# The scatter of expert outputs from GpSimd into the per-choice DRAM buffer of the mixture-of-experts stage

A Trainium2 kernel in raw Bass, reviewed for correctness before it was run.

## The reference

~~~python
import numpy as np
import jax
import jax.numpy as jnp
def _softmax(x, axis=-1):
    return jax.nn.softmax(x, axis=axis)
def _gelu(x):
    return jax.nn.gelu(x, approximate=True)
def _silu(x):
    return jax.nn.silu(x)
def _sigmoid(x):
    return jax.nn.sigmoid(x)
def _layernorm(x, axis=-1, eps=1e-05):
    m = jnp.mean(x, axis=axis, keepdims=True)
    v = jnp.var(x, axis=axis, keepdims=True)
    return (x - m) / jnp.sqrt(v + eps)
def _scatter_add(tgt, idx, src, axis=0):
    return tgt.at[idx].add(src)
def _segment_sum(src, seg, n):
    return jax.ops.segment_sum(src, seg, n)
kernel_name = 'mk_decoder_preln_d1_seqx_r8_63ef2a'
def setup_inputs(seed: int=0):
    np.random.seed(seed)
    _w = jnp.asarray
    def _rec_inputs():
        import jax
        import jax.numpy as jnp
        _rk = jax.random.key(seed)
        x = 7.22e-05 + 1 * jax.random.normal(jax.random.fold_in(_rk, 1), (16, 256, 128), jnp.float32)
        _lenS = 256 - jax.random.randint(jax.random.fold_in(_rk, 7), (16,), 0, max(1, 256 // 4) + 1, jnp.int32)
        _lenS2 = 64 - jax.random.randint(jax.random.fold_in(_rk, 8), (16,), 0, max(1, 64 // 4) + 1, jnp.int32)
        _ctx_1024P = jax.random.normal(jax.random.fold_in(_rk, 11), (16, 16, 128), jnp.float32)
        _ctx_1024c = jax.random.dirichlet(jax.random.fold_in(_rk, 511), 0.3 * jnp.ones((16,), jnp.float32), (16, 64))
        _ctx_1024t = jnp.einsum('bsk,bkd->bsd', _ctx_1024c, _ctx_1024P)
        _ctx_1024t = _ctx_1024t * jax.lax.rsqrt(jnp.mean(jnp.square(_ctx_1024t)) + 1e-12) * 0.953939
        ctx_1024 = 4.13588e-05 + 0.999923 * (_ctx_1024t + 0.3 * jax.random.normal(jax.random.fold_in(_rk, 611), (16, 64, 128), jnp.float32))
        _validS = jnp.arange(256)[None, :] < _lenS[:, None]
        _validS2 = jnp.arange(64)[None, :] < _lenS2[:, None]
        _causal = jnp.tril(jnp.ones((256, 256), dtype=bool))
        mask_1x1xSxS2_ik0 = jnp.where(jnp.broadcast_to(_validS2[0:1, None, None, :], (1, 1, 256, 64)), 0, 1).astype(jnp.int32)
        return (x, ctx_1024, mask_1x1xSxS2_ik0)
    x, ctx_1024, mask_1x1xSxS2_ik0 = _rec_inputs()
    def _L0_attn_setup():
        import jax, jax.numpy as jnp
        import numpy as np
        from jax import lax
        D_MODEL = 128
        D_INNER = 256
        D_STATE = 16
        D_CONV = 4
        DT_RANK = 64
        B, L = (2, 256)
        LN_EPS = 1e-05
        def _layernorm(x, g, b):
            mu = jnp.mean(x, axis=-1, keepdims=True)
            var = jnp.mean(jnp.square(x - mu), axis=-1, keepdims=True)
            return (x - mu) * lax.rsqrt(var + LN_EPS) * g + b
        def _selective_scan(x_h, dt, Bm, Cm, A):
            b = x_h.shape[0]
            xs = (jnp.swapaxes(x_h, 0, 1), jnp.swapaxes(dt, 0, 1), jnp.swapaxes(Bm, 0, 1), jnp.swapaxes(Cm, 0, 1))
            h0 = jnp.zeros((b, D_INNER, D_STATE), x_h.dtype)
            def step(ht, inp):
                x_t, dt_t, B_t, C_t = inp
                dA = jnp.exp(dt_t[..., None] * A)
                dB = dt_t[..., None] * B_t[:, None, :]
                ht = dA * ht + dB * x_t[..., None]
                y_t = jnp.sum(ht * C_t[:, None, :], axis=-1)
                return (ht, y_t)
            _, ys = lax.scan(step, h0, xs)
            return jnp.swapaxes(ys, 0, 1)
        key = jax.random.key(seed)
        ks = jax.random.split(key, 10)
        s = 0.02
        x = jax.random.normal(ks[0], (B, L, D_MODEL), dtype=jnp.float32)
        ln_g = jnp.ones((D_MODEL,), jnp.float32)
        ln_b = jnp.zeros((D_MODEL,), jnp.float32)
        W_in = jax.random.normal(ks[1], (2 * D_INNER, D_MODEL)) * s
        W_x = jax.random.normal(ks[2], (DT_RANK + 2 * D_STATE, D_INNER)) * s
        W_dt = jax.random.normal(ks[3], (D_INNER, DT_RANK)) * s
        b_dt = jax.random.normal(ks[4], (D_INNER,)) * s
        W_out = jax.random.normal(ks[5], (D_MODEL, D_INNER)) * s
        conv_w = jax.random.normal(ks[6], (D_INNER, 1, D_CONV)) * s
        conv_b = jnp.zeros((D_INNER,), jnp.float32)
        A_log = jnp.log(jnp.tile(jnp.arange(1, D_STATE + 1, dtype=jnp.float32), (D_INNER, 1)))
        D_param = jnp.ones((D_INNER,), jnp.float32)
        alpha = jnp.full((1,), 0.5, jnp.float32)
        return dict(x=x, ln_g=ln_g, ln_b=ln_b, W_in=W_in, W_x=W_x, W_dt=W_dt, b_dt=b_dt, W_out=W_out, conv_w=conv_w, conv_b=conv_b, A_log=A_log, D_param=D_param, alpha=alpha)
    _L0_attn_all = _L0_attn_setup()
    _L0_attn_in = {k: v for k, v in _L0_attn_all.items() if k in ('ln_g', 'ln_b', 'W_in', 'W_x', 'W_dt', 'b_dt', 'W_out', 'conv_w', 'conv_b', 'A_log', 'D_param', 'alpha')}
    del _L0_attn_all
    def _L0_xattn_setup():
        import jax, jax.numpy as jnp
        import numpy as np
        D_MODEL = 128
        N_HEAD = 16
        BATCH = 4
        SEQ = 256
        key = jax.random.key(seed)
        ks = jax.random.split(key, 12)
        s = 1.0 / np.sqrt(D_MODEL)
        inp = {'q': jax.random.normal(ks[0], (BATCH, SEQ, D_MODEL), jnp.float32), 'k': jax.random.normal(ks[1], (BATCH, SEQ, D_MODEL), jnp.float32), 'v': jax.random.normal(ks[2], (BATCH, SEQ, D_MODEL), jnp.float32), 'mask': jnp.tril(jnp.ones((SEQ, SEQ), jnp.int32))[None, None, :, :], 'w_q': jax.random.normal(ks[3], (D_MODEL, D_MODEL), jnp.float32) * s, 'b_q': jax.random.normal(ks[4], (D_MODEL,), jnp.float32) * s, 'w_k': jax.random.normal(ks[5], (D_MODEL, D_MODEL), jnp.float32) * s, 'b_k': jax.random.normal(ks[6], (D_MODEL,), jnp.float32) * s, 'w_v': jax.random.normal(ks[7], (D_MODEL, D_MODEL), jnp.float32) * s, 'b_v': jax.random.normal(ks[8], (D_MODEL,), jnp.float32) * s, 'w_o': jax.random.normal(ks[9], (D_MODEL, D_MODEL), jnp.float32) * s, 'b_o': jax.random.normal(ks[10], (D_MODEL,), jnp.float32) * s}
        return inp
    _L0_xattn_all = _L0_xattn_setup()
    _L0_xattn_in = {k: v for k, v in _L0_xattn_all.items() if k in ('w_q', 'b_q', 'w_k', 'b_k', 'w_v', 'b_v', 'w_o', 'b_o')}
    del _L0_xattn_all
    def _L0_ffn_setup():
        import jax, jax.numpy as jnp
        import numpy as np
        N_EMBD = 128
        N_EXPERTS = 8
        TOP_K = 2
        B, T = (4, 256)
        key = jax.random.key(seed)
        ks = jax.random.split(key, 8)
        C, E, H = (N_EMBD, N_EXPERTS, 4 * N_EMBD)
        s_in = 1.0 / np.sqrt(C)
        s_hid = 1.0 / np.sqrt(H)
        x = jax.random.normal(ks[0], (B, T, C), dtype=jnp.float32)
        W1 = jax.random.uniform(ks[1], (E, C, H), minval=-s_in, maxval=s_in, dtype=jnp.float32)
        b1 = jax.random.uniform(ks[2], (E, H), minval=-s_in, maxval=s_in, dtype=jnp.float32)
        W2 = jax.random.uniform(ks[3], (E, H, C), minval=-s_hid, maxval=s_hid, dtype=jnp.float32)
        b2 = jax.random.uniform(ks[4], (E, C), minval=-s_hid, maxval=s_hid, dtype=jnp.float32)
        Wg = jax.random.uniform(ks[5], (C, E), minval=-s_in, maxval=s_in, dtype=jnp.float32)
        bg = jax.random.uniform(ks[6], (E,), minval=-s_in, maxval=s_in, dtype=jnp.float32)
        return {'x': x, 'W1': W1, 'b1': b1, 'W2': W2, 'b2': b2, 'Wg': Wg, 'bg': bg}
    _L0_ffn_all = _L0_ffn_setup()
    _L0_ffn_in = {k: v for k, v in _L0_ffn_all.items() if k in ('W1', 'b1', 'W2', 'b2', 'Wg', 'bg')}
    del _L0_ffn_all
    return {'x': x, 'ctx_1024': ctx_1024, 'mask_1x1xSxS2_ik0': mask_1x1xSxS2_ik0, 'L0_attn_ln_g': _L0_attn_in['ln_g'], 'L0_attn_ln_b': _L0_attn_in['ln_b'], 'L0_attn_W_in': _L0_attn_in['W_in'], 'L0_attn_W_x': _L0_attn_in['W_x'], 'L0_attn_W_dt': _L0_attn_in['W_dt'], 'L0_attn_b_dt': _L0_attn_in['b_dt'], 'L0_attn_W_out': _L0_attn_in['W_out'], 'L0_attn_conv_w': _L0_attn_in['conv_w'], 'L0_attn_conv_b': _L0_attn_in['conv_b'], 'L0_attn_A_log': _L0_attn_in['A_log'], 'L0_attn_D_param': _L0_attn_in['D_param'], 'L0_attn_alpha': _L0_attn_in['alpha'], 'L0_xattn_w_q': _L0_xattn_in['w_q'], 'L0_xattn_b_q': _L0_xattn_in['b_q'], 'L0_xattn_w_k': _L0_xattn_in['w_k'], 'L0_xattn_b_k': _L0_xattn_in['b_k'], 'L0_xattn_w_v': _L0_xattn_in['w_v'], 'L0_xattn_b_v': _L0_xattn_in['b_v'], 'L0_xattn_w_o': _L0_xattn_in['w_o'], 'L0_xattn_b_o': _L0_xattn_in['b_o'], 'L0_ffn_W1': _L0_ffn_in['W1'], 'L0_ffn_b1': _L0_ffn_in['b1'], 'L0_ffn_W2': _L0_ffn_in['W2'], 'L0_ffn_b2': _L0_ffn_in['b2'], 'L0_ffn_Wg': _L0_ffn_in['Wg'], 'L0_ffn_bg': _L0_ffn_in['bg']}
def reference(x, ctx_1024, mask_1x1xSxS2_ik0, L0_attn_ln_g, L0_attn_ln_b, L0_attn_W_in, L0_attn_W_x, L0_attn_W_dt, L0_attn_b_dt, L0_attn_W_out, L0_attn_conv_w, L0_attn_conv_b, L0_attn_A_log, L0_attn_D_param, L0_attn_alpha, L0_xattn_w_q, L0_xattn_b_q, L0_xattn_w_k, L0_xattn_b_k, L0_xattn_w_v, L0_xattn_b_v, L0_xattn_w_o, L0_xattn_b_o, L0_ffn_W1, L0_ffn_b1, L0_ffn_W2, L0_ffn_b2, L0_ffn_Wg, L0_ffn_bg):
    import jax
    import jax.numpy as jnp
    def _L0_attn_ref(x, ln_g, ln_b, W_in, W_x, W_dt, b_dt, W_out, conv_w, conv_b, A_log, D_param, alpha):
        import jax, jax.numpy as jnp
        import numpy as np
        from jax import lax
        D_MODEL = 128
        D_INNER = 256
        D_STATE = 16
        D_CONV = 4
        DT_RANK = 64
        B, L = (2, 256)
        LN_EPS = 1e-05
        def _layernorm(x, g, b):
            mu = jnp.mean(x, axis=-1, keepdims=True)
            var = jnp.mean(jnp.square(x - mu), axis=-1, keepdims=True)
            return (x - mu) * lax.rsqrt(var + LN_EPS) * g + b
        def _selective_scan(x_h, dt, Bm, Cm, A):
            b = x_h.shape[0]
            xs = (jnp.swapaxes(x_h, 0, 1), jnp.swapaxes(dt, 0, 1), jnp.swapaxes(Bm, 0, 1), jnp.swapaxes(Cm, 0, 1))
            h0 = jnp.zeros((b, D_INNER, D_STATE), x_h.dtype)
            def step(ht, inp):
                x_t, dt_t, B_t, C_t = inp
                dA = jnp.exp(dt_t[..., None] * A)
                dB = dt_t[..., None] * B_t[:, None, :]
                ht = dA * ht + dB * x_t[..., None]
                y_t = jnp.sum(ht * C_t[:, None, :], axis=-1)
                return (ht, y_t)
            _, ys = lax.scan(step, h0, xs)
            return jnp.swapaxes(ys, 0, 1)
        residual = x
        h = _layernorm(x, ln_g, ln_b)
        x_and_res = h @ W_in.T
        x_h, res = jnp.split(x_and_res, [D_INNER], axis=-1)
        xc = jnp.swapaxes(x_h, 1, 2)
        xc = lax.conv_general_dilated(xc, conv_w, window_strides=(1,), padding=[(D_CONV - 1, 0)], dimension_numbers=('NCH', 'OIH', 'NCH'), feature_group_count=D_INNER)
        xc = xc + conv_b[None, :, None]
        x_h = jax.nn.silu(jnp.swapaxes(xc, 1, 2))
        x_dbl = x_h @ W_x.T
        dt, Bm, Cm = jnp.split(x_dbl, [DT_RANK, DT_RANK + D_STATE], axis=-1)
        dt = jax.nn.softplus(dt @ W_dt.T + b_dt)
        A = -jnp.exp(A_log)
        y = _selective_scan(x_h, dt, Bm, Cm, A) + x_h * D_param
        y = y * jax.nn.silu(res)
        out = y @ W_out.T
        return residual + alpha * out
    def _L0_xattn_ref(q, k, v, mask, w_q, b_q, w_k, b_k, w_v, b_v, w_o, b_o):
        import jax, jax.numpy as jnp
        import numpy as np
        D_MODEL = 128
        N_HEAD = 16
        BATCH = 4
        SEQ = 256
        batch, q_len, d_model = q.shape
        k_len = k.shape[1]
        n_d = d_model // N_HEAD
        qh = (q @ w_q.T + b_q).reshape(batch, q_len, N_HEAD, n_d).transpose(0, 2, 1, 3)
        kh = (k @ w_k.T + b_k).reshape(batch, k_len, N_HEAD, n_d).transpose(0, 2, 1, 3)
        vh = (v @ w_v.T + b_v).reshape(batch, k_len, N_HEAD, n_d).transpose(0, 2, 1, 3)
        score = jnp.einsum('bhqd,bhkd->bhqk', qh, kh) / jnp.sqrt(jnp.float32(n_d))
        score = jnp.where(mask == 0, jnp.float32(-1000000000.0), score)
        attn = jax.nn.softmax(score, axis=-1)
        out = jnp.einsum('bhqk,bhkd->bhqd', attn, vh)
        out = out.transpose(0, 2, 1, 3).reshape(batch, q_len, d_model)
        return out @ w_o.T + b_o
    def _L0_ffn_ref(x, W1, b1, W2, b2, Wg, bg):
        import jax, jax.numpy as jnp
        import numpy as np
        N_EMBD = 128
        N_EXPERTS = 8
        TOP_K = 2
        B, T = (4, 256)
        gate_scores = jax.nn.softmax(jnp.einsum('btc,ce->bte', x, Wg) + bg, axis=-1)
        h = jax.nn.relu(jnp.einsum('btc,ech->bteh', x, W1) + b1)
        expert_out = jnp.einsum('bteh,ehc->btec', h, W2) + b2
        topk_scores, topk_idx = jax.lax.top_k(gate_scores, TOP_K)
        top_probs = jax.nn.softmax(topk_scores, axis=-1)
        sel = jnp.take_along_axis(expert_out, topk_idx[..., None], axis=2)
        out = jnp.sum(sel * top_probs[..., None], axis=2)
        return out
    x = x + _L0_attn_ref(_layernorm(x, axis=-1), L0_attn_ln_g, L0_attn_ln_b, L0_attn_W_in, L0_attn_W_x, L0_attn_W_dt, L0_attn_b_dt, L0_attn_W_out, L0_attn_conv_w, L0_attn_conv_b, L0_attn_A_log, L0_attn_D_param, L0_attn_alpha)
    x = x + _L0_xattn_ref(_layernorm(x, axis=-1), ctx_1024, ctx_1024, mask_1x1xSxS2_ik0, L0_xattn_w_q, L0_xattn_b_q, L0_xattn_w_k, L0_xattn_b_k, L0_xattn_w_v, L0_xattn_b_v, L0_xattn_w_o, L0_xattn_b_o)
    x = x + _L0_ffn_ref(_layernorm(x, axis=-1), L0_ffn_W1, L0_ffn_b1, L0_ffn_W2, L0_ffn_b2, L0_ffn_Wg, L0_ffn_bg)
    return x
_drawn_inputs = setup_inputs
def setup_inputs(seed=0):
    import zlib
    import numpy as np
    out = dict(_drawn_inputs(seed))
    spreads = {'L0_attn_ln_g': (1.0, 0.6),
     'L0_attn_ln_b': (0.0, 0.8),
     'L0_attn_conv_b': (0.0, 0.8),
     'L0_attn_D_param': (1.0, 0.6)}
    factors = {'L0_attn_W_in': 8.0,
     'L0_attn_W_x': 8.0,
     'L0_attn_W_dt': 8.0,
     'L0_attn_b_dt': 8.0,
     'L0_attn_W_out': 8.0,
     'L0_attn_conv_w': 8.0,
     'L0_attn_A_log': 8.0,
     'L0_xattn_b_q': 27.968,
     'L0_xattn_b_k': 200.0,
     'L0_ffn_b1': 200.0,
     'L0_ffn_b2': 200.0,
     'ctx_1024': 8.0,
     'L0_xattn_w_q': 8.0,
     'L0_xattn_w_k': 8.0,
     'L0_xattn_w_v': 8.0,
     'L0_xattn_b_v': 37.964,
     'L0_xattn_w_o': 8.0,
     'L0_xattn_b_o': 64.0,
     'L0_ffn_W1': 25.634,
     'L0_ffn_W2': 8.0,
     'L0_ffn_Wg': 8.0,
     'L0_ffn_bg': 64.0}
    for name, (base, spread) in spreads.items():
        noise = np.random.default_rng([zlib.crc32(name.encode()), seed]).standard_normal(out[name].shape)
        drawn = base * np.exp(spread * noise) if base else spread * noise
        out[name] = jnp.asarray(drawn.astype(out[name].dtype))
    for name, factor in factors.items():
        out[name] = (out[name] * factor).astype(out[name].dtype)
    return out
~~~

## The kernel before

This version passed the check below.

Parts that the change does not touch are left out, as marked.

~~~python
import concourse.bass as bass
from concourse import mybir
from contextlib import ExitStack
ALU = mybir.AluOpType
ACT = mybir.ActivationFunctionType
BF16 = mybir.dt.bfloat16
F32 = mybir.dt.float32
I32 = mybir.dt.int32
U32 = mybir.dt.uint32
AX = mybir.AxisListType
P = 128
BATCH, SEQ, D = 16, 256, 128
DI, NST, DTR, TAPS = 256, 16, 64, 4
KEYS, HEADS, HD = 64, 16, 8
EXPERTS, HID = 8, 512
NB = 2
TOK = NB * SEQ
NTT = TOK // P
ROUNDS = BATCH // NB
DT = DI // P
NC = 4
CHUNKS = NB * NST // NC
STEPS = CHUNKS * DT
RING = 4
LAG = 2
BCR = 4
HP = HEADS // 2
GW = 32
QT = SEQ // P
HC = HID // P
EPS = 1e-5
ROWS = BATCH * SEQ
GT = 2
GROUP = GT * P
SPARE = EXPERTS * GROUP
SPLIT = 6
NM, RS, ID, E0 = D, D + 1, D + 2, D + 3
ROW = D + 4
NOWHERE = 1 << 20
RINGS = 7
REC = 2 * HID + HC + D
YR = 4
FINAL = 4
EXP_LN = "natural_log_exp_and_others"
MASKED = -1e30
# ... lines 46 to 51 left out
PARTS = [Part(0, SPLIT, 0, 0)]
PARTS.append(Part(SPLIT, ROUNDS, EXPERTS * PARTS[0].region + SPARE, PARTS[0].groups))
GROUPS = PARTS[0].groups + PARTS[1].groups
BEFORE = 3
FINAL_AT = PARTS[1].group + 5
# ... lines 57 to 65 left out
def decoder(nc, x, ctx_in, mask, ln_g, ln_b, W_in, W_x, W_dt, b_dt, W_out, conv_w, conv_b, A_log, D_param,
            alpha, w_q, b_q, w_k, b_k, w_v, b_v, w_o, b_o, W1, b1, W2, b2, Wg, bg,
            c_ident, c_center, c_mean, c_pick, c_pickmax, c_blk, c_iota, out):
    with ExitStack() as es:
        def sb(name, shape, dt=F32):
            return es.enter_context(nc.sbuf_tensor(name, shape, dt))
        def ps(name, shape, dt=F32):
            return es.enter_context(nc.psum_tensor(name, shape, dt))
        def sem(name):
            return es.enter_context(nc.semaphore(name))
# ... lines 76 to 83 left out
        E = sb("E", [P, NB, HP, SEQ])
# ... lines 85 to 144 left out
        BC = sb("BC", [P, BCR, 2, NC, SEQ])
        bcd = nc.dram_tensor("bcd", (2, NB, 2, NST, SEQ), F32).ap()
# ... lines 147 to 151 left out
        KT = sb("KT", [P, NB, KEYS])
# ... lines 153 to 167 left out
        x2d = nc.dram_tensor("x2d", (ROUNDS, P, NTT, D), F32).ap()
# ... lines 169 to 200 left out
        xsd = nc.dram_tensor("xsd", (PARTS[1].base + EXPERTS * PARTS[1].region + SPARE, ROW), F32).ap()
        y2d = nc.dram_tensor("y2d", (2 * ROWS, D), F32).ap()
        recs = nc.dram_tensor("recs", (EXPERTS, P, REC), F32).ap()
# ... lines 204 to 212 left out
        xg = soft[:, 1, :].rearrange("p (a t) -> p a t", a=2)
        yr = prod[:, 0, :, :].rearrange("p n s -> p (n s)").rearrange("p (a i c) -> p a i c", a=YR, i=GT)
        late = sb("late", [P, 2, GT])
        back = sb("back", [P, RINGS, GT], I32)
# ... lines 217 to 219 left out
        U = Rp[:, 0:2, :, :].rearrange("p a n s -> p (a n) s")
        DTX = Rp[:, 2, :, :]
        mscratch = Rp[:, 0, :, :].rearrange("p n s -> p (n s)")[:, 0:NB * QT * HEADS].rearrange("p (t h) -> p t h", h=HEADS)
        Y = ps("Y", [P, DT, SEQ])
        Mb = ps("Mb", [P, DT, 512])
        M = [Mb[:, d, :] for d in range(DT)]
        T = [ps("T0", [P, 512]), ps("T1", [P, 512])]
# ... lines 227 to 303 left out
        s_acc = [sem(f"s_acc{i}") for i in range(FINAL)]
        s_y = [sem(f"s_y{i}") for i in range(YR)]
        s_wt = sem("s_wt")
        s_e = [sem(f"s_e{i}") for i in range(FINAL)]
# ... lines 308 to 316 left out
        FIRST = 16 * len(first_loads)
# ... lines 318 to 337 left out
        WALL = 16 * len(loads)
# ... lines 339 to 345 left out
        NTURN = len(turns)
        SCALED = DT * TAPS // 4 + 2 + DT
        MIXER = DT * TAPS // 4 + 2 + DT
        NPRE = 1 + DT * TAPS + 8
        block = es.enter_context(nc.Block())
        LASTS = 2 * STEPS
# ... lines 352 to 366 left out
        TRIO = ((0, 1), (4, 5)), ((2, 3), (6, 7))
# ... lines 368 to 374 left out
        def _(sp):
# ... lines 376 to 489 left out
            def scattered(groups):
                for i in range(YR):
                    sp.wait_ge(s_y[i], 16 * GT * len(range(i, groups, YR)))
            sp.wait_ge(s_rec, 16 * (2 + 2 * EXPERTS))
            sp.wait_ge(s_tab, 1)
# ... lines 495 to 533 left out
        def _(pe):
# ... lines 535 to 585 left out
            def direct(r, b):
                for d in range(DT):
                    mm(Y[:, d, :], diagD[:, d, :], xh[:, r % 2, d, b * SEQ:(b + 1) * SEQ], start=False, stop=False, skip_group_check=True)
            def steps_in(r):
                pe.wait_ge(Aa.sem, Aa.at("xd", r))
# ... lines 591 to 602 left out
            def mixer_out(r):
                pe.wait_ge(s_xres, r + 1)
                mm(T[0][:, :], ident[:, :], xres[:, r % 2, :], stop=False)
                pe.wait_ge(s_gy, NB * (r + 1))
                for d in range(DT):
                    m = mm(T[0][:, :], woutT[:, d, :], gy[:, d, :], start=False, stop=d == DT - 1)
                m.then_inc(s_wo, 1)
            def turn_contexts(n):
# ... lines 611 to 636 left out
            def scores(r, i):
# ... lines 638 to 640 left out
                for h in range(2):
# ... lines 642 to 645 left out
                    rows = slice(64 * h, 64 * h + 64)
                    mm(T[h][:, :], qT[rows, b, t * P:(t + 1) * P], Kbd[rows, b, 8 * h:8 * h + 8, :], stop=False)
                for h in range(2):
                    mm(T[h][:, :], identb[:, :], mbias[:, t, :].unsqueeze(1).to_broadcast([P, 8, KEYS]), start=False).then_inc(Tp.sem, 1)
            def turn_max(r):
                pe.wait_ge(Tv.sem, Tv.at("me", r))
# ... lines 652 to 654 left out
            def scores_t(r, b, g):
                pe.wait_ge(Ta.sem, Ta.at(("m", "e00", "e01", "e10")[2 * b + g], r))
                for i in range(2):
                    for h in range(2):
                        hp, rows = TRIO[g][h][i], slice(64 * h, 64 * h + 64)
                        mm(T[h][:, i * SEQ:(i + 1) * SEQ], Kbd[rows, b, 2 * hp:2 * hp + 2, :], qT[rows, b, :],
                           start=i == 0, stop=False, skip_group_check=True)
                for i in range(2):
                    for h in range(2):
                        o, hp = T[h][:, i * SEQ:(i + 1) * SEQ], TRIO[g][h][i]
                        mm(o, selmax[:, hp, :], nmT[:, b * SEQ:(b + 1) * SEQ], start=False, stop=False, skip_group_check=True)
                        for t in range(QT):
                            m = mm(o[:, t * P:(t + 1) * P], mbias2[:, t, :, :], identb[:, :], start=False, stop=True,
                                   skip_group_check=True)
                m.then_inc(Tp.sem, 1)
# ... lines 670 to 679 left out
            def att_out(r):
                pe.wait_ge(Tv.sem, Tv.at("n", r))
                for t in range(NTT):
                    to, tok = T[1][:, t * P:(t + 1) * P], slice(t * P, (t + 1) * P)
                    mm(to, oT[:, tok], attT[:, 3, :], stop=False)
                    m = mm(to, x1T[:, r % 2, tok], ident[:, :], start=False)
                m.then_inc(Tp.sem, 1)
            def scores_e(r):
# ... lines 688 to 694 left out
                for t in range(NTT):
                    to, tok = Gates[part_of(r)][:, t * (EXPERTS + 1):(t + 1) * (EXPERTS + 1)], slice(t * P, (t + 1) * P)
                    mm(to, oT[:, tok], wowg[:, :], stop=False)
                    m = mm(to, x1T[:, r % 2, tok], cwg[:, :], start=False)
                m.then_inc(Fp.sem, 1)
            def places(r):
# ... lines 701 to 912 left out
        def _(act):
            A = act.activation
# ... lines 915 to 1161 left out
                    if k == 14:
                        copy_max(r - 1)
                    if k >= 14:
                        exps(r - 1, 0, k - 14)
            act.wait_ge(s_pre, 1)
            act.wait_ge(s_first, FIRST)
            copy_x(0)
            square_x(0)
            inverse_roots_x(0)
            scan_input(0)
            act.wait_ge(s_w, WALL)
            A(Aneg[:, :, :], alog[:, :, :], ACT.Exp).then_inc(s_prea, 1)
            def copy_weights(first, last):
                for i in range(first, last):
                    src, dst, rows, cols = turns[i]
                    act.wait_ge(s_tr, i + 1)
                    v = T[i % 2][0:cols, 0:src.shape[1] * rows].rearrange("p (n c) -> p n c", c=rows)
                    if i == SCALED:
                        A(dst, v, ACT.Copy, scale=alph[:, 0:1]).then_inc(s_tc, 1)
                    elif isinstance(dst, int):
                        A(wxT[:, dst, 0:DTR], v[:, 0, 0:DTR], ACT.Copy)
                        A(wxT[:, dst, DTR + 1:], v[:, 0, DTR:], ACT.Copy).then_inc(s_tc, 1)
                    else:
                        A(dst, v, ACT.Copy).then_inc(s_tc, 1)
            copy_weights(2, MIXER)
            first_half()
            act.wait_ge(s_pre, NPRE)
            decays(0, 0)
            decays(0, 1)
            decays(0, 2)
            copy_weights(MIXER, NTURN)
            def body(r, k):
                g = r * STEPS + k + 3
                if g < ROUNDS * STEPS:
                    decays(*divmod(g, STEPS))
                slot(r, k)
            rounds(body)
            lasts(drain, 0, BEFORE)
            def tile_in(j):
                act.wait_ge(s_tt, j + 1)
                if j >= 2:
                    act.wait_ge(s_ub, j - 1)
                A(xg[:, j % 2, :], Turned[min(j, 2)], ACT.Copy).then_inc(s_xg, 1)
            def tile_relu(j):
                act.wait_ge(s_ua, j + 1)
                if j >= 2:
                    act.wait_ge(s_dn, j - 1)
                for i in range(HC // 2):
                    A(hid[:, j % 2, i, :], Up[j % 2][0][:, i, :], ACT.Relu, bias=b1r[:, j % RINGS, i:i + 1]).then_inc(s_ra, 1)
            tile_in(0)
            tile_in(1)
            for j in range(GROUPS):
                a, b = slots_of(j)
                tile_relu(j)
                if j + 2 < GROUPS:
                    tile_in(j + 2)
                lasts(drain, a, b + 1)
                if j == PARTS[1].group:
                    act.wait_ge(s_wt, 2)
                    A(wt[:, 1, :], wt[:, 1, :], ACT.Exp).then_inc(s_wt, 1)
        @block.gpsimd
        def _(pool):
            TT = pool.tensor_tensor
            def residual(r):
                pool.wait_ge(Av.sem, Av.at("xn", r))
                if r >= 2:
                    pool.wait_ge(s_x1, r - 1)
                TT(xres[:, r % 2, :], xT[:, :], xn[:, :], ALU.add).then_inc(s_xres, 1)
            def times_c(r, k):
                g = r * STEPS + k
                pool.wait_ge(s_sc, g + 1)
                if g >= RING:
                    pool.wait_ge(s_ns, g - RING + 1)
                TT(prod[:, k % RING, :, :], hst[:, k % RING, :, :], BC[:, (k // 2) % BCR, 1, :, :], ALU.mult).then_inc(s_pd, 1)
            def fold(r, k):
                pool.wait_ge(s_pd, r * STEPS + k + 1)
                TT(prod[:, k % RING, 0:NC // 2, :], prod[:, k % RING, 0:NC // 2, :], prod[:, k % RING, NC // 2:NC, :], ALU.add).then_inc(s_fd, 1)
            wide = [P, NTT, EXPERTS]
            def scaled_logits(r):
                pool.wait_ge(Fa.sem, Fa.at("rs", r))
                pool.wait_ge(Fv.sem, Fv.at("lg", r))
                if r:
                    pool.wait_ge(Fa.sem, Fa.at("e", r - 1))
                TT(lg[:, :, :], lg[:, :, :], x2o[:, :, RS:RS + 1].to_broadcast(wide), ALU.mult).then_inc(Fg.sem, 1)
                pool.wait_ge(Fg.sem, Fg.at("ml", r))
                TT(nl[:, :, :], bgn[:, :].unsqueeze(1).to_broadcast(wide), lg[:, :, :], ALU.subtract).then_inc(Fg.sem, 1)
            def row_ids(r):
                if r:
                    pool.wait_ge(s_xs, 16 * 2 * NTT * r)
                pool.tensor_copy(x2o[:, :, ID], ids[:, r, :]).then_inc(Fg.sem, 1)
            def picks(r):
                pool.wait_ge(Fv.sem, Fv.at(f"i{NTT - 1}", r))
                TT(gaps[:, r * NTT:(r + 1) * NTT], top[:, :, 1], top[:, :, 0], ALU.subtract).then_inc(Fg.sem, 1)
                pool.tensor_copy(x2o[:, :, E0], topi[:, :, 0]).then_inc(Fg.sem, 1)
            def row_slots(r):
                pool.wait_ge(Fv.sem, Fv.at("sf", r))
                if r:
                    pool.wait_ge(s_xs, 16 * 2 * NTT * r)
                pool.tensor_copy(slots[:, :, :], slotf[:, :, :]).then_inc(Fg.sem, 1)
            def scatter(r, n):
                t, c = divmod(n, 2)
                if n == 0:
                    pool.wait_ge(s_bl[r], 32 + 16 * (r in (0, SPLIT)))
                    pool.wait_ge(Fg.sem, Fg.at("sl", r))
                    pool.wait_ge(Fa.sem, Fa.at("rs", r))
                    pool.wait_ge(Ta.sem, Ta.at("x2", r))
                pool.indirect_dma_start(out=xsd[:, :], out_offset=bass.IndirectOffsetOnAxis(ap=slots[:, c, t:t + 1], axis=0),
                                        in_=x2o[:, t, :], in_offset=None).then_inc(s_xs, 16)
            def slot(r, k):
                ln, nxt = ahead(r)
                prev, tail = behind(r)
                if tail:
                    if k == 7:
                        row_ids(r - 2)
                    if k == (9 if r == ROUNDS - 1 else 8):
                        picks(r - 2)
                if nxt and k == 8:
                    residual(r + 1)
                if tail and r < ROUNDS - 1:
                    if k == 13:
                        scatter(r - 2, 1)
                    if k == 14:
                        scatter(r - 2, 2)
                    if k == 15:
                        for n in range(3, 2 * NTT):
                            scatter(r - 2, n)
            def drain(r, k):
                prev, tail = behind(r)
                if tail:
                    if k == 6:
                        scaled_logits(r - 2)
                    if k == 7:
                        row_ids(r - 2)
                    if k == 10:
                        picks(r - 2)
                    if k == 12:
                        row_slots(r - 2)
                    if k >= STEPS - 3:
                        for n in ((0, 1), (2, 3, 4), (5, 6, 7))[k - STEPS + 3]:
                            scatter(r - 2, n)
            pool.memset(blank[:, :, :], 0.0).then_inc(s_bk, 1)
            pool.wait_ge(s_bk, 1)
            pool.memset(blank[:, :, ID:ID + 1], float(NOWHERE)).then_inc(s_bk, 1)
            pool.iota(idi[:, :, :], [[NTT, ROUNDS], [1, NTT]], base=0, channel_multiplier=ROUNDS * NTT).then_inc(s_id0, 1)
            pool.iota(counti[:, :], [[GROUP, PARTS[0].groups + 1]], base=0, channel_multiplier=0).then_inc(s_id0, 1)
            pool.wait_ge(s_id0, 2)
            pool.tensor_copy(rows[:, :], counti[:, :]).then_inc(s_id0, 1)
            pool.tensor_copy(ids[:, :, :], idi[:, :, :]).then_inc(s_id0, 1)
            pool.wait_ge(s_id0, 4)
            pool.wait_ge(s_w, WALL)
            pool.tensor_scalar(bgn[:, :], bgs[:, :], -1.0, None, ALU.mult).then_inc(s_bg, 1)
            pool.wait_ge(s_bg, 1)
            for d in range(DT):
                pool.tensor_scalar(diagD[:, d, :], ident[:, :], dpar[:, d:d + 1], None, ALU.mult).then_inc(s_dg, 1)
            residual(0)
            folds = ((), (0,), (1, 2), (), (3, 4), (5,), (), (6, 7), (8,), (), (9,), (10,), (11, 12), (13,), (14,), (15,))
            def body(r, k):
                tail = behind(r)[1]
                times_c(r, k)
                if tail:
                    if k == 5:
                        scaled_logits(r - 2)
                    if k == 12:
                        row_slots(r - 2)
                    if k == 13 and r < ROUNDS - 1:
                        scatter(r - 2, 0)
                    if k == 12 and r == ROUNDS - 1:
                        for n in range(2 * NTT):
                            scatter(r - 2, n)
                for f in folds[k]:
                    fold(r, f)
                slot(r, k)
            rounds(body)
            lasts(drain, 0, BEFORE)
            def tile_back(j):
                pool.wait_ge(s_ys, j + 1)
                for i in range(GT):
                    at = back[:, j % RINGS, i:i + 1]
                    pool.indirect_dma_start(out=y2d[:, :], out_offset=bass.IndirectOffsetOnAxis(ap=at, axis=0),
                                            in_=yr[:, j % YR, i, :], in_offset=None, bounds_check=2 * ROWS - 1,
                                            oob_is_err=False).then_inc(s_y[j % YR], 16)
            for j in range(GROUPS):
                a, b = slots_of(j)
                if j:
                    tile_back(j - 1)
                lasts(drain, a, b + 1)
            tile_back(GROUPS - 1)
        @block.vector
        def _(v):
            v.memset(Vg[:, :, :, :], 0.0)
            v.memset(ones[:, :, :], 0.0).then_inc(s_pres, 1)
            v.wait_ge(s_pres, 1)
            for i in range(2):
                for h in range(2):
                    v.memset(ones[64 * h:64 * h + 64, i, (2 * i + h) * HD:(2 * i + h + 1) * HD], 1.0)
            v.memset(wxT[:, :, DTR:DTR + 1], 0.0)
            v.memset(oner[:, :], 0.0).then_inc(s_pres, 1)
            v.wait_ge(s_pres, 2)
            v.memset(oner[DTR:DTR + 1, :], 1.0)
            v.memset(hpad[:, :, 0:TAPS - 1], 0.0)
            v.memset(dA[:, :, :, 0:1], 0.0)
            v.memset(nm[:, :, :, :], 0.0)
            v.memset(epsc[:, 0:1], EPS)
            v.memset(epsc[:, 1:2], EPS * EPS)
            v.memset(hot[:, :, :, :], 0.0)
            v.memset(onesb[:, :], 1.0)
            v.memset(cwg[:, EXPERTS:EXPERTS + 1], -1.0 / D)
            v.memset(onec[:, :], 1.0).then_inc(s_pre, 1)
            def normed(r):
                v.wait_ge(Aa.sem, Aa.at("rs", r))
                v.tensor_tensor(xn[:, :], M[0], rstd[:, :], ALU.mult).then_inc(Av.sem, 1)
            def normed_input(r):
                v.wait_ge(Aa.sem, Aa.at("rs2", r))
                v.scalar_tensor_tensor(xn2[:, :], M[0], lng[:, 0:1], sq[:, :], ALU.mult, ALU.mult).then_inc(Av.sem, 1)
            def steps(r):
                v.wait_ge(Aa.sem, Aa.at("L", r))
                part = late_half(r)
                v.scalar_tensor_tensor(dtm[:, r % 2, :, part], Mb[:, :, part], 0.0, soft[:, :, part], ALU.max, ALU.add).then_inc(Av.sem, 1)
            def first_steps():
                v.wait_ge(Ha.sem, Ha.at("L", 0))
                half = slice(0, SEQ)
                v.scalar_tensor_tensor(dtm[:, 0, :, half], Mb[:, :, half], 0.0, soft[:, :, half], ALU.max, ALU.add).then_inc(Hv.sem, 1)
            def steps_x(r, b):
                if r or b:
                    v.wait_ge(Av.sem, Av.at("dt", r))
                else:
                    v.wait_ge(Hv.sem, Hv.at("dt", 0))
                if r or b:
                    v.wait_ge(s_u, r * STEPS + b * (STEPS // 2))
                half = slice(b * SEQ, (b + 1) * SEQ)
                v.tensor_tensor(DTX[:, :, :], dtm[:, r % 2, :, half], xh[:, r % 2, :, half], ALU.mult).then_inc(s_dx, 1)
            def inputs(r, k):
                b, c, d = step_of(k)
                if r and k == 14:
                    v.wait_ge(Tv.sem, Tv.at("me", r - 1))
                if r >= 2 and k == soon(r, 10) + 1:
                    v.wait_ge(Fv.sem, Fv.at("hot", r - 2))
                if r >= 2 and k == 13:
                    v.wait_ge(Fv.sem, Fv.at("ch", r - 2))
                if d == 0:
                    v.wait_ge(s_bc[(k // 2) % BCR], 16 * (r * (CHUNKS // BCR) + k // 2 // BCR + 1))
                if c == 0:
                    v.wait_ge(s_dx, r * NB + b + 1)
                if r or k:
                    v.wait_ge(s_sc, r * STEPS + k)
                v.tensor_tensor(U, BC[:, (k // 2) % BCR, 0, :, :], DTX[:, d, :].unsqueeze(1).to_broadcast([P, NC, SEQ]),
                                ALU.mult).then_inc(s_u, 1)
            def scan(r, k):
                g = r * STEPS + k
                v.wait_ge(s_ex, g + 1)
                v.wait_ge(s_u, g + 1)
                if g >= RING:
                    v.wait_ge(s_pd, g - RING + 1)
                v.tensor_tensor_scan(hst[:, k % RING].rearrange("p n s -> p (n s)"), dA[:, k % RING].rearrange("p n s -> p (n s)"),
                                     U.rearrange("p n s -> p (n s)"), 0.0, ALU.mult, ALU.add).then_inc(s_sc, 1)
            def gate(r, b):
                v.wait_ge(s_ns, r * STEPS + 8 * (b + 1))
                if b == 0 and r:
                    v.wait_ge(s_wo, r)
                half = slice(b * SEQ, (b + 1) * SEQ)
                v.tensor_tensor(gy[:, :, half], Y[:, :, :], sres[:, r % 2, :, half], ALU.mult).then_inc(s_gy, 1)
            def att_normed(r):
                v.wait_ge(Ta.sem, Ta.at("rs", r))
                v.scalar_tensor_tensor(xq[:, :], T[0][:, :], ncbo[:, 0:1], rstdt[:, :], ALU.add, ALU.mult).then_inc(Tv.sem, 1)
            def maxima(r, i):
                for h in range(2):
                    v.wait_ge(Tp.sem, Tp.at(f"s{i}{'ab'[h]}", r))
                    v.tensor_reduce(mx[:, i, h * 8:h * 8 + 8], T[h][:, :].rearrange("p (h k) -> p h k", k=KEYS), AX.X, ALU.max).then_inc(Tv.sem, 1)
            def split_max(r):
                part = mpart[:, :, :] if r == ROUNDS - 1 else mscratch
                v.wait_ge(Tv.sem, Tv.at("mx3b", r))
                if r < ROUNDS - 1:
                    v.wait_ge(s_sc, (r + 1) * STEPS + 14)
                v.tensor_scalar(nm[:, :, 0, 0:HEADS], mx[:, :, :], -1.0, None, ALU.mult).then_inc(Tv.sem, 1)
                v.wait_ge(Tv.sem, Tv.at("ma", r))
                v.scalar_tensor_tensor(part, mx[:, :, :], -1.0, nm[:, :, 0, 0:HEADS], ALU.mult, ALU.subtract).then_inc(Tv.sem, 1)
                v.wait_ge(Tv.sem, Tv.at("mb", r))
                v.tensor_copy(nm[:, :, 1, 0:HEADS], part).then_inc(Tv.sem, 1)
                v.wait_ge(Tv.sem, Tv.at("mc", r))
                v.tensor_tensor(nm[:, :, 2, 0:HEADS], part, nm[:, :, 1, 0:HEADS], ALU.subtract).then_inc(Tv.sem, 1)
            def normalise(r):
                v.wait_ge(Ta.sem, Ta.at("rd", r))
                if r:
                    v.wait_ge(Fp.sem, Fp.at("g", r - 1))
                v.tensor_tensor(oT[:, :], T[0][:, :], rden[:, :], ALU.mult).then_inc(Tv.sem, 1)
            def go(ins, name, r):
                ins.then_inc(Fv.sem, 1)
                v.wait_ge(Fv.sem, Fv.at(name, r))
            def logits(r):
                v.wait_ge(Fp.sem, Fp.at("g", r))
                got = Gates[part_of(r)].rearrange("p (t e) -> p t e", t=NTT)
                if r:
                    v.wait_ge(s_xs, 16 * 2 * NTT * r)
                v.tensor_copy(x2o[:, :, NM], got[:, :, EXPERTS]).then_inc(Fv.sem, 1)
                if r:
                    v.wait_ge(Fg.sem, Fg.at("nl", r - 1))
                v.tensor_copy(lg[:, :, :], got[:, :, 0:EXPERTS]).then_inc(Fv.sem, 1)
            def least(r):
                v.wait_ge(Fg.sem, Fg.at("nl", r))
                if r:
                    v.wait_ge(Fa.sem, Fa.at("e", r - 1))
                v.tensor_reduce(lmin[:, :], nl[:, :, :], AX.X, ALU.min).then_inc(Fv.sem, 1)
            def select(r):
                v.wait_ge(Fa.sem, Fa.at("e", r))
                if r:
                    v.wait_ge(Fg.sem, Fg.at("e0", r - 1))
                for t in range(NTT):
                    v.max(top[:, t, :], pr[:, t, :]).then_inc(Fv.sem, 1)
                v.wait_ge(Fv.sem, Fv.at(f"t{NTT - 1}", r))
                v.memset(idle[:, 1:2], 0.0)
                for t in range(NTT):
                    v.max_index(topi[:, t, :], top[:, t, :], pr[:, t, :]).then_inc(Fv.sem, 1)
                v.wait_ge(Fv.sem, Fv.at(f"i{NTT - 1}", r))
                if r + 2 < ROUNDS:
                    v.wait_ge(s_sc, (r + 2) * STEPS + soon(r + 2, 10) + 1)
                v.tensor_copy(Picked[part_of(r)], topi[:, :, 0:2].rearrange("p t c -> p c t")).then_inc(Fv.sem, 1)
                v.wait_ge(Fv.sem, Fv.at("pk", r))
                every = iota[:, :].unsqueeze(1).unsqueeze(1).to_broadcast([P, 2, NTT, EXPERTS])
                v.tensor_tensor(hot[:, :, NTT:2 * NTT, :], Picked[part_of(r)].unsqueeze(3).to_broadcast([P, 2, NTT, EXPERTS]), every,
                                ALU.is_equal).then_inc(Fv.sem, 1)
            def places(r):
                v.wait_ge(Fp.sem, Fp.at("pf", r))
                if r + 2 < ROUNDS:
                    v.wait_ge(s_sc, (r + 2) * STEPS + 13)
                got = Counts[part_of(r)].rearrange("p (t e) -> p t e", e=EXPERTS)
                placed = Placed[part_of(r)]
                from_ = first[:, part_of(r), :] if r in (0, SPLIT) else base[:, 1 - r % 2, :]
                v.tensor_tensor(placed, got, from_.unsqueeze(1).to_broadcast([P, NTT + 1, EXPERTS]), ALU.add).then_inc(Fv.sem, 1)
                v.wait_ge(Fv.sem, Fv.at("pos", r))
                v.tensor_copy(base[:, r % 2, :], placed[:, NTT, :]).then_inc(Fv.sem, 1)
                v.tensor_tensor(chosen[:, :, :, :], hot[:, :, NTT:2 * NTT, :], placed[:, 0:NTT, :].unsqueeze(1).to_broadcast([P, 2, NTT, EXPERTS]),
                                ALU.mult).then_inc(Fv.sem, 1)
                v.wait_ge(Fv.sem, Fv.at("ch", r))
                if r:
                    v.wait_ge(Fg.sem, Fg.at("sl", r - 1))
                v.tensor_reduce(slotf[:, :, :], chosen[:, :, :, :], AX.X, ALU.add).then_inc(Fv.sem, 1)
            def middle(r, k):
                ln, nxt = ahead(r)
                prev, tail = behind(r)
                if r == 0 and k == 3:
                    steps(0)
                if r == 0 and k == 5:
                    normed(1)
                if nxt and k == (1 if r else 5):
                    normed_input(r + 1)
                if tail:
                    if k == 6:
                        logits(r - 2)
                    if k == 8:
                        least(r - 2)
                if k == 11 and r < ROUNDS:
                    gate(r, 0)
                if nxt and k == 12:
                    steps(r + 1)
                if prev and k == 13:
                    maxima(r - 1, 2)
                if k == 7 and r < ROUNDS:
                    steps_x(r, 1)
                if nxt and k == 15:
                    steps_x(r + 1, 0)
                if ln and k == 15:
# ... lines 1523 to 1589 left out
            nxt_(v.tensor_scalar(keep[:, :, :], mask_i[:, :, :], 0.0, None, ALU.not_equal))
            nxt_(v.tensor_scalar(mbias[:, :, :], keep[:, :, :], -MASKED, MASKED, ALU.mult, ALU.add))
            for t in range(QT):
                nxt_(v.tensor_copy(mbias2[:, t, :, :], mbias[:, t, :].unsqueeze(1).to_broadcast([P, 2, KEYS])))
# ... lines 1594 to 1597 left out
            def attention_scale():
                v.wait_ge(s_tr, NTURN + 1)
                nxt_(v.tensor_tensor(bo[:, :], bo[:, :], T[0][:, SEQ:SEQ + 1], ALU.add))
            def routing_constants(k):
                if k == 1:
                    v.tensor_copy(cwg[:, 0:EXPERTS], T[0][:, SEQ + 8:SEQ + 8 + EXPERTS]).then_inc(s_kv, 1)
                    for i, part in enumerate(PARTS):
                        v.tensor_scalar(first[:, i, :], iota[:, :], float(part.region), float(part.base), ALU.mult, ALU.add).then_inc(s_kv, 1)
                    v.wait_ge(s_id0, 4)
                    v.tensor_tensor_scan(tri[:, :], onesb[:, :], ident[:, :], 0.0, ALU.mult, ALU.add).then_inc(s_kv, 1)
                    v.wait_ge(s_kv, 4)
                    v.tensor_tensor(tri[:, :], tri[:, :], ident[:, :], ALU.subtract).then_inc(s_k, 1)
# ... lines 1610 to 1622 left out
            def group_table(i):
# ... lines 1624 to 1644 left out
                then(v.tensor_tensor(over, full.unsqueeze(2).to_broadcast(each), rows[:, 0:most].unsqueeze(1).to_broadcast(each), ALU.is_gt))
                then(v.tensor_reduce(full, over, AX.X, ALU.add))
                then(v.tensor_scalar(full, full, float(GROUP), None, ALU.mult))
                then(v.tensor_scalar(jump, full, -1.0, float(part.region), ALU.mult, ALU.add))
                then(v.tensor_tensor_scan(ends, onesb[:, 0:EXPERTS], full, 0.0, ALU.mult, ALU.add))
                then(v.tensor_tensor(pa, rows[:, 0:n].unsqueeze(2).to_broadcast(wide), ends.unsqueeze(1).to_broadcast(wide), ALU.is_ge))
                then(v.tensor_tensor(ps_, pa, jump.unsqueeze(1).to_broadcast(wide), ALU.mult))
                then(v.tensor_reduce(from_, ps_, AX.X, ALU.add))
                then(v.scalar_tensor_tensor(table[:, 0, at], from_, float(part.base), rows[:, 0:n], ALU.add, ALU.add))
                then(v.tensor_reduce(expert[:, at], pa, AX.X, ALU.add))
                then(v.tensor_scalar(table[:, 1, at], expert[:, at], float(EXPERTS - 1), None, ALU.min))
                v.sem_inc(s_tab, 1)
            def tile_norm(j):
# ... lines 1658 to 1661 left out
                for i in range(GT):
                    m = v.tensor_scalar(xl[:, j % 2, i, :], xr[:, n, i, 0:D], xr[:, n, i, NM:NM + 1], xr[:, n, i, RS:RS + 1], ALU.add, ALU.mult)
                m.then_inc(s_nm, 1)
                v.tensor_scalar(late[:, j % 2, :], xr[:, n, :, E0], expert[:, j:j + 1], float(ROWS), ALU.not_equal, ALU.mult).then_inc(s_late, 1)
                v.wait_ge(s_late, 2 * j + 1)
                if j >= RINGS:
                    v.wait_ge(s_y[(j - RINGS) % YR], 16 * GT * ((j - RINGS) // YR + 1))
                v.tensor_tensor(back[:, n, :], late[:, j % 2, :], xr[:, n, :, ID], ALU.add).then_inc(s_late, 1)
            def tile_relu(j):
                v.wait_ge(s_ub, j + 1)
                if j >= 2:
                    v.wait_ge(s_dn, j - 1)
                for i in range(HC // 2):
                    c = HC // 2 + i
                    v.tensor_scalar(hid[:, j % 2, c, :], Up[j % 2][1][:, i, :], b1r[:, j % RINGS, c:c + 1], 0.0, ALU.add, ALU.max).then_inc(s_rb, 1)
            def tile_out(j):
                v.wait_ge(s_dn, j + 1)
                if j >= YR:
                    v.wait_ge(s_y[j % YR], 16 * GT * (j // YR))
                v.tensor_tensor(yr[:, j % YR, :, :], Down, b2r[:, j % RINGS, :].unsqueeze(1).to_broadcast([P, GT, D]), ALU.add).then_inc(s_ys, 1)
            def softmax_gaps():
                v.wait_ge(Fa.sem, Fa.all(ROUNDS - 1))
# ... lines 1684 to 1687 left out
            def weights():
                v.wait_ge(s_wt, 3)
                v.tensor_scalar(wt[:, 0, :], wt[:, 1, :], 1.0, None, ALU.add).then_inc(s_wt, 1)
                v.wait_ge(s_wt, 4)
                v.reciprocal(wt[:, 0, :], wt[:, 0, :]).then_inc(s_wt, 1)
# ... lines 1693 to 1695 left out
            def results(i, c):
# ... lines 1697 to 1700 left out
                for t in range(i * n, (i + 1) * n):
                    if c:
                        v.wait_ge(s_fin, 2 * n * i + t - i * n + 1)
                    v.scalar_tensor_tensor(acc[:, t, :], ys[c][:, t, :], wt[:, c, t:t + 1], acc[:, t, :], ALU.mult, ALU.add).then_inc(s_fin, 1)
            group_table(0)
            lasts(drain, 0, BEFORE - 1)
# ... lines 1707 to 1730 left out
_INS = ['x', 'ctx_1024', 'mask_1x1xSxS2_ik0', 'L0_attn_ln_g', 'L0_attn_ln_b', 'L0_attn_W_in', 'L0_attn_W_x',
# ... lines 1732 to 1735 left out
def constants():
    import numpy as np
    eye = np.eye(P, dtype=np.float32)
    pick = np.tile(np.eye(2 * NST, dtype=np.float32), (3, 1))
    pickmax = np.tile(np.eye(32, HEADS, dtype=np.float32), (3, 1))
    blk = (np.arange(P)[:, None] // HD == np.arange(HEADS)[None]).astype(np.float32)
    iota = np.tile(np.arange(EXPERTS, dtype=np.float32), (P, 1))
    return {"ident": eye, "center": eye - np.float32(1.0 / D), "mean": np.full((P, P), 1.0 / D, np.float32),
            "pick": pick, "pickmax": pickmax, "blk": blk, "iota": iota}
def kernel(**inputs):
# ... lines 1746 to 1748 left out
    from concourse.bass_utils import run_bass_kernel_spmd as _run
    nc = _bacc.Bacc("TRN2", target_bir_lowering=False, num_devices=1)
    arrays, args = {}, []
    for name, a in [(n, inputs[n]) for n in _INS] + list(constants().items()):
        a = _np.ascontiguousarray(a)
        arrays[f"in_{name}"] = a
        args.append(nc.dram_tensor(f"in_{name}", a.shape, _mybir.dt.from_np(a.dtype), kind="ExternalInput").ap())
    args.append(nc.dram_tensor("out_0", (BATCH, SEQ, D), _mybir.dt.float32, kind="ExternalOutput").ap())
# ... lines 1757 to 1760 left out
~~~

## The change

Each group of rows run through an expert is sent back to token order by an indirect DMA into `y2d`, one row per token and choice. The change makes that scatter combine with the destination by `compute_op=ALU.add`, so that contributions landing on one row are summed in DRAM. The offsets, the bounds check that drops padding rows and the per-slot `s_y` semaphores stay as they are.

~~~diff
--- before.py
+++ after.py
@@ -1338,9 +1338,9 @@
                 for i in range(GT):
                     at = back[:, j % RINGS, i:i + 1]
                     pool.indirect_dma_start(out=y2d[:, :], out_offset=bass.IndirectOffsetOnAxis(ap=at, axis=0),
                                             in_=yr[:, j % YR, i, :], in_offset=None, bounds_check=2 * ROWS - 1,
-                                            oob_is_err=False).then_inc(s_y[j % YR], 16)
+                                            oob_is_err=False, compute_op=ALU.add).then_inc(s_y[j % YR], 16)
             for j in range(GROUPS):
                 a, b = slots_of(j)
                 if j:
                     tile_back(j - 1)
~~~

## The check

The check is the build for the chip, then a run in the instruction-level simulator with its race detector on. The run must end, and the outputs must be finite and agree with the reference within bounds. The ways it can end:

A. it passes
B. a data race: two accesses to the same memory (SBUF, PSUM or DRAM) that nothing orders, a PSUM bank conflict among them
C. a semaphore race: a wait that different increments can meet, or an increment or clear that is not ordered with a wait and can change what the wait sees
D. deadlock or hang: instructions wait on each other for ever, whether the build finds the cycle, the simulator stops, or the run times out
E. NaN or inf turns up in an output or on the way
F. wrong values: finite, but they differ from the reference by more than the check allows
G. a read of memory that was never written or still holds another tile's data, or an access out of bounds
H. the build refuses the kernel: no space, an operand or instruction that the hardware rules do not allow, or a check of the builder such as low-precision accumulation
I. the chip stops the program with an error

## The review, before the run

The change turns a plain indirect write into a read-modify-write. Its source, offsets and semaphores are unchanged, so the new question is what the destination holds when the DMA reads it.

**Destination contents (least trusted).** `y2d = nc.dram_tensor("y2d", (2 * ROWS, D), F32).ap()` is an internal tensor of 8192 rows of 128 floats. In the code shown its only writer is the scatter in `tile_back`. The zero-fill work that can be seen serves the other buffer. `blank` is `[.., ROW]` wide with `NOWHERE` in column `ID`, and the `s_bl` waits guard the scatters into `xsd`.

`y2d` never needed a fill before, because the plain scatter covers every row exactly once. Under the add, that exact coverage means each row's first and only access begins with a read of bytes nobody wrote. The simulator fills such memory with NaN, and NaN plus the expert output is NaN.

The first case is `tile_back(0)`. Every in-bounds row it touches becomes NaN. `results` then evaluates `ys[c][:, t, :]` times `wt` plus `acc`, so the NaN would reach `acc` and the output for both choices. No later plain write repairs it. The result is right only if elided code zeroes `y2d`, or if the simulator hands out zeroed DRAM.

**Row uniqueness.** `back` is `late + ID`. `late` is 0 when the group's expert equals `E0`, and `ROWS` = 4096 otherwise. `ids` comes from an iota of `32*p + 4*r + t`, which gives 0..4095 once each. A token's two experts differ, so each of the 8192 rows is hit once. No two in-flight adds share a row, which closes both lost additions and duplicate indices within one DMA. It also means that the add has nothing useful to accumulate.

**Padding rows.** Blank rows carry `ID` = 1 << 20, above `bounds_check=2 * ROWS - 1` = 8191. With `oob_is_err=False` they are dropped, as before.

**Races.** The two DMAs of a group, and those of neighbouring groups, are unordered with each other, as they were when plain. The earlier version passed with those overlapping whole-tensor access patterns, and the actual rows are disjoint. A detector that treats the add's read side more coarsely could still object, but this is unlikely. The later loads of `y2d` wait in `scattered`: `16 * GT * len(range(i, groups, YR))` on each of the four `s_y`.

**Semaphore counts.** Each `tile_back(j)` still issues GT = 2 DMAs of 16, adding 32 to `s_y[j % 4]`.
- `tile_out(4)` waits for 32 on `s_y[0]`, which is group 0 complete, before it rewrites `yr` slot 0.
- `tile_norm(7)` waits `s_y[0]` ≥ 32 before it reuses `back` slot 0.
- Counts are untouched, so no wait is starved and no new hang appears.

**Source.** `pool.wait_ge(s_ys, j + 1)` orders `tile_out`'s write of `yr` ahead of the scatter. The offsets in `back` are written by `tile_norm` on VectorE, earlier in the same group's chain. This is unchanged.

**Legality.** The Trainium skill's page "DMA: Bandwidth & Descriptors" makes accumulate a feature of GpSimd-issued DMAs only, and names indirect scatter with accumulate-add as an existing form. This DMA is issued from `pool`. Source and destination are both F32, so no cast is mixed in. A row is 128 elements, below the page's 2048-element limit for the compute unit. A builder refusal of the add together with `bounds_check` cannot be excluded, but nothing shown suggests it.

**Numerics.** With a zeroed destination the add would be exact. With NaN it is not finite. The failure could be reported as a never-written read rather than as a non-finite value, but NaN fill points to the non-finite check.

Chances: A 6%, B 6%, C 1%, D 1%, E 66%, F 4%, G 10%, H 5%, I 1%.

Forecast: E.

## The result

The version produced NaN or inf.

~~~text
NonfiniteError: y2d has 131072 nan elements, 100%
~~~

## Why

The fault is the argument added to the scatter in `tile_back`: `oob_is_err=False, compute_op=ALU.add).then_inc(s_y[j % YR], 16)`. Without it, each in-bounds row of `yr` replaces a row of `y2d`. With it, the DMA first reads the destination row, adds the `yr` row and writes the sum. The destination has become an input.

No line shown gives that input a value. `y2d = nc.dram_tensor("y2d", (2 * ROWS, D), F32).ap()` is scratch DRAM, and the only writer printed is this scatter. The `blank` tile is `xsd`'s filler: its `ID` column holds `NOWHERE`, a field that `y2d` rows do not have. The simulator fills never-written memory with NaN, so the first add into a row is NaN plus a finite expert output, which is NaN.

Nothing repairs the row afterwards. `ids` numbers the tokens `32*p + 4*r + t`, so 0 to 4095 each appear once. `back` is that number, plus `ROWS` when the group's expert is not the token's first choice. Two choices over 4096 tokens make 8192 destinations, each hit once. Blank rows carry 1 << 20 and fall to `bounds_check=2 * ROWS - 1`. Exact single coverage is what made a plain write sufficient without a fill, and it is also why each add meets the initial fill.

The message fits. `y2d` has 8192 × 128 = 1,048,576 elements, so 131072 is an eighth of it: 1024 rows of 128. One scatter moves at most 128 rows, or 16384 elements, so the count is not that of one scatter. It does fit one final load: a choice has 4096 rows, `FINAL = 4`, and a quarter is 1024 rows. The check therefore probably fired when the first such quarter was read back after the scatters. The load's own lines are left out, so this is an inference from the arithmetic. The 100% says that no element in the reported access was finite, so no fill in the left-out lines had given those rows a finite starting value.

The smallest repair is to remove `compute_op=ALU.add`. That restores the earlier version exactly, and that version passed the check. It cures the fault: the destination is no longer read, and no sum is lost, because no row receives two contributions. The two choices are combined later by `scalar_tensor_tensor` in `results`, from `ys[0]` and `ys[1]`.

Keeping the add would need a zero fill of all 8192 rows that is complete before `tile_back(0)`, for example with its completion semaphore waited on by GpSimd. This is not run, and it would spend DMA traffic to add zero.

The `s_y` and `s_ys` counts, the offsets, the padding bounds and the `yr` ring have nothing to do with the fault. They are the same in both versions.

The evidence does not settle which instruction raised the error. Nor does it settle whether other checks would have objected to the accumulating DMAs had `y2d` been zeroed.

## On a chip

Yes, it would do harm unless the bytes at `y2d` happened to be zero: the Trainium skill's page "DMA: Bandwidth & Descriptors" says an accumulating DMA reads its destination and writes it later, so each expert output would be added to whatever bytes HBM held at `y2d`. No line shown clears those bytes, and nothing shown says what they would be, so the result could be wrong while still finite.

## The review in hindsight

The forecast was right. The deciding step was to ask what the destination holds once the write becomes a read-modify-write: "each row's first and only access begins with a read of bytes nobody wrote". The review also checked that the visible fill belongs to `xsd`, noted that no later plain write repairs the row, and used the numbering of `ids` and `back` to show that each row is hit once, which closed lost additions and duplicate indices.

It kept G apart from E.

It followed the NaN on to `acc` and the output. The tool named `y2d` itself, so the non-finite check objected before that. This does not change the letter.

## What to carry to other kernels

When a DMA changes from a plain write to an accumulate, its destination becomes an input, so look for the line that gives every touched row a starting value before the first add. A scratch buffer that is covered exactly once by plain writes before it is read needs no fill, and loses that property as soon as the write accumulates. Work out how many contributions each row receives: if it is one and the row would start at zero, the accumulate gains nothing and the plain write is the right form.
